# A change to a kernel

A Trainium2 kernel in Tile. Each change is traced through the code before it is run; then its result is given, and at the end why.

## The kernel

This version passes the check below. Parts that the changes do not touch are left out, as marked.

~~~python
from contextlib import ExitStack
import concourse.bass as bass
import concourse.tile as tile
from concourse import mybir
from concourse.bass import ds
from concourse.expressions import smin
from concourse.masks import make_identity
from concourse._compat import with_exitstack
F32 = mybir.dt.float32
BF16 = mybir.dt.bfloat16
I32 = mybir.dt.int32
I16 = mybir.dt.int16
AF = mybir.ActivationFunctionType
ALU = mybir.AluOpType
AX = mybir.AxisListType
PSUM = bass.MemoryType.PSUM
DRAM = bass.MemoryType.DRAM
SP = mybir.EngineType.SP
P = 128
D = 256
R = 8
H = 4
HD = 64
HW = HD + 1
NE = 4
EPS = 1e-5
SLOPE = 0.2
BIG = 1e30
EP = 120
EG = 85
U = 16
CAP = U * P
# ... lines 33 to 39 stand in the diff
C = UG * P
PAD = 19 * P
@with_exitstack
def kernel_body(
    ctx: ExitStack,
    tc: tile.TileContext,
    x: bass.AP,
    src: bass.AP,
    dst: bass.AP,
    edge_type_8: bass.AP,
    conv_w: bass.AP,
    attn_l: bass.AP,
    attn_r: bass.AP,
    h_bias: bass.AP,
    sW1: bass.AP,
    sb1: bass.AP,
    sW2: bass.AP,
    sb2: bass.AP,
    sW3: bass.AP,
    sb3: bass.AP,
    eW1: bass.AP,
    eb1: bass.AP,
    eW2: bass.AP,
    eb2: bass.AP,
    eW3: bass.AP,
    eb3: bass.AP,
    gW: bass.AP,
    gb: bass.AP,
    out: bass.AP,
):
    nc = tc.nc
    N = x.shape[0]
    E = src.shape[0]
    NT = -(-N // P)
# ... lines 74 to 77 left out
    NBLK = -(-(E - CAP) // S)
    NQ = NB
    assert EP * EG * GPP == E and 512 <= N < 32768 and NBLK * S + 64 <= E
    dram = ctx.enter_context(tc.tile_pool(name="dram", bufs=1, space=DRAM))
    feat = dram.tile([N * R, H * HW], F32, name="feat")
    erp_d = dram.tile([N + P, H, 3, R], BF16, name="erp_d")
    xb_d = dram.tile([N + P, D], F32, name="xb_d")
    x1_d = dram.tile([N, D], F32, name="x1_d")
    rec = dram.tile([E + PAD, 4], I32, name="rec")
# ... lines 87 to 93 stand in the diff
    lo_d = dram.tile([KT, P], F32, name="lo_d")
    n_d = dram.tile([KT, P], F32, name="n_d")
    uns_d = dram.tile([EP], F32, name="uns_d")
    mnmx = dram.tile([2, NGRP], F32, name="mnmx")
    lohi_d = dram.tile([NT, 2], I32, name="lohi_d")
    const = ctx.enter_context(tc.tile_pool(name="const", bufs=1))
    ident = const.tile([P, P], F32, name="ident")
    make_identity(nc, ident)
    eps = const.tile([P, 1], F32, name="eps")
    nc.vector.memset(eps, EPS)
    lo_sb = const.tile([1, KT * P], I32, name="lo_sb")
    n_sb = const.tile([1, KT * P], I32, name="n_sb")
    n0_sb = const.tile([1, KT * P], I32, name="n0_sb")
    nbc = const.tile([P, NBLK], F32, name="nbc")
    rowid = const.tile([P, NBLK + 1], F32, name="rowid")
    bad = const.tile([1, 1], I32, name="bad")
    lohi = const.tile([1, NT * 2], I32, name="lohi")
    hb = const.tile([P, D], F32, name="hb")
    def bcast(dst_ap, src_ap, n):
        nc.sync.dma_start(dst_ap, bass.AP(tensor=src_ap.tensor, offset=src_ap.offset, ap=[[0, P], [1, n]]))
    def layernorm(pool, xg, n, name, m=P):
# ... lines 115 to 123 left out
        for t in range(n):
            nc.vector.tensor_scalar(xn[:m, t, :], xg[:m, t, :], mv[:m, t, 0:1], rs[:m, t:t + 1],
                                    op0=ALU.subtract, op1=ALU.mult)
# ... lines 127 to 129 left out
    wf = ctx.enter_context(tc.tile_pool(name="wffn", bufs=1))
# ... lines 131 to 143 left out
    before = wf.tile([P, NE, NE], F32, name="before")
# ... lines 145 to 147 left out
    it8 = wf.tile([P, UL, R], F32, name="it8")
    nc.gpsimd.iota(it8, pattern=[[0, UL], [1, R]], base=0, channel_multiplier=0,
# ... lines 150 to 158 left out
    for i in range(2):
        cf = wf.tile([2 * H, P + 1], F32, name=f"car{i}")
        nc.gpsimd.memset(cf, -BIG)
        carry.append((cf, wf.tile([2 * H, P], F32, name=f"turn{i}")))
    nc.gpsimd.memset(b3, 0.0)
    def expert_weights():
# ... lines 165 to 171 left out
        with nc.allow_non_contiguous_dma(reason="small biases, once"):
# ... lines 173 to 188 left out
    lp = ctx.enter_context(tc.tile_pool(name="lb", bufs=2))
    with ExitStack() as cx:
        wp = cx.enter_context(tc.tile_pool(name="wconv", bufs=1))
        xp = cx.enter_context(tc.tile_pool(name="xa", bufs=2))
        gp = cx.enter_context(tc.tile_pool(name="groups", bufs=1))
# ... lines 194 to 196 left out
        RH = R * H
        NW = RH * HD
        GH = 7
        NG = -(-RH // GH)
        LEAD = 6
        w = wp.tile([P, 2, NW + 2 * RH], F32, name="w")
        featv = feat.rearrange("(n r) f -> n (r f)", r=R)
# ... lines 204 to 209 left out
        def per_rows(q, dram_of, sb_of, store):
            if (q + 1) * T * P <= N:
                d, s = dram_of(q * T * P, T * P).rearrange("(j p) f -> p j f", p=P), sb_of(slice(0, P), slice(0, T))
                nc.sync.dma_start(*((d, s) if store else (s, d)))
                return
            for j in range(min(T, NT - q * T)):
                m = q * T + j
                f = fresh(m) if store else 0
                d, s = dram_of(start(m) + f, P - f), sb_of(slice(f, P), j)
                nc.sync.dma_start(*((d, s) if store else (s, d)))
        def load_x(q):
            if q * T >= NT:
# ... lines 222 to 228 left out
        def residual(q):
            if q * T >= NT:
                return
            xg, n = quad[q], min(T, NT - q * T)
            xb = xp.tile([P, T, D], F32, name="xb")
            nc.gpsimd.tensor_add(xb[:, :n], xg[:, :n], hb[:, None, :].to_broadcast([P, n, D]))
            per_rows(q, lambda r, n: xb_d[r:r + n, :], lambda p, j: xb[p, j], True)
        def norm(m):
            if m >= NT:
# ... lines 238 to 243 left out
        def turn(m, eng):
            if m >= NT:
# ... lines 246 to 252 left out
        def group(m, g, eng):
            t = tiles[m]
            if "fo" not in t:
                t["fo"] = xp.tile([P, RH, HW], F32, name="fo", bufs=LEAD + 1)
            h0, h1 = g * GH, min((g + 1) * GH, RH)
            c0, c1 = h0 * HD, h1 * HD if g < NG - 1 else NW + 2 * RH
            ps = pf.tile([P, 512], F32, name="ps")[:, :c1 - c0]
            for k in range(2):
                nc.tensor.matmul(ps, t["xT"][:, k, :], w[:, k, c0:c1], start=k == 0, stop=k == 1)
            n = (h1 - h0) * HD
            eng(t["fo"][:, h0:h1, :HD], ps[:, :n].rearrange("p (a d) -> p a d", d=HD))
            if g == NG - 1:
# ... lines 265 to 269 left out
                if m == NT - 1:
                    dest_pieces(q, j + 1)
        def store(m, h0=0, h1=RH):
            t, f = tiles[m], fresh(m)
            nc.sync.dma_start(featv[start(m) + f:start(m) + P, h0 * HW:h1 * HW],
                              t["fo"][f:, h0:h1].rearrange("p a d -> p (a d)"))
            q, j = divmod(m, T)
            if j == T - 1 and m < NT - 1:
                dest_pieces(q, j + 1)
        def dest_pieces(q, n):
            er = quad.pop((q, "er"))
            del quad[q]
            erp = xp.tile([P, T, H, 3, R], BF16, name="erp")
# ... lines 283 to 289 left out
        def attention(s, ab):
# ... lines 291 to 294 left out
            nc.vector.tensor_reduce(w[:, k, NW + i * RH + q * 8:NW + i * RH + q * 8 + 8], pr, AX.X, ALU.add)
        def edge_records(cl):
# ... lines 297 to 304 left out
            uns = gp.tile([EP, nch], F32, name="uns")
            ep = cl.enter_context(tc.tile_pool(name="edges", bufs=2))
            for c in range(nch):
                c0 = c * n
                s_sb = ep.tile([EP, n], I32, name="s_sb")
                nc.sync.dma_start(s_sb, srcv[:, c0:c0 + n])
                t_sb = ep.tile([EP, n], I32, name="t_sb")
                nc.sync.dma_start(t_sb, typv[:, c0:c0 + n])
                d_sb = ep.tile([EP, n + 1], I32, name="d_sb")
                if c:
                    nc.sync.dma_start(d_sb, dstv[:, c0 - 1:c0 + n])
                else:
                    nc.vector.memset(d_sb[:, 0:1], -1)
                    nc.sync.dma_start(d_sb[:, 1:], dstv[:, :n])
                    with nc.allow_non_contiguous_dma(reason="one edge of each partition, once"):
                        nc.sync.dma_start(d_sb[1:EP, 0:1], dstv[0:EP - 1, EC - 1:EC])
                yield
                r_sb = ep.tile([EP, n, 4], I32, name="r_sb")
                nc.vector.scalar_tensor_tensor(r_sb[:, :, 0], s_sb, float(R), t_sb, op0=ALU.mult, op1=ALU.add)
# ... lines 324 to 332 left out
                nc.sync.dma_start(recv[:, c0:c0 + n, :], r_sb)
                nc.sync.dma_start(d16v[:, c0:c0 + n], d16)
                yield
                nc.vector.tensor_reduce(uns[:, c:c + 1], dn, AX.X, ALU.max)
                yield
            cl.close()
            pad = gp.tile([P, PAD // P, 4], I32, name="pad")
# ... lines 340 to 342 left out
            padd = gp.tile([P, PAD // P], I16, name="padd")
            nc.gpsimd.memset(padd, -1)
            zx = gp.tile([P, D], F32, name="zx")
# ... lines 346 to 350 left out
            nc.sync.dma_start(erp_d[N:N + P].rearrange("n h k r -> n (h k r)"),
                              zx.bitcast(BF16)[:, :R * 3 * H])
            yield
            WN = 64
            FAR = float(1 << 23)
            dw = gp.tile([P, KT, WN + 1], I32, name="dw")
            nc.gpsimd.memset(dw, -1)
            jj = gp.tile([P, WN], F32, name="jj")
            nc.gpsimd.iota(jj, pattern=[[1, WN]], base=0, channel_multiplier=0,
                           allow_small_or_imprecise_dtypes=True)
            first = gp.tile([P, KT], F32, name="first")
            irow = gp.tile([P, 1], F32, name="irow")
# ... lines 363 to 365 left out
            for k in range(KT):
                nc.vector.tensor_scalar(first[:, k:k + 1], irow, float(S), float(k * P * S), op0=ALU.mult,
                                        op1=ALU.add)
            nc.sync.dma_start(dw[0:1, 0, 1:], dst[0:WN].rearrange("(o c) -> o c", o=1))
            for k in range(KT):
                a = 1 if k == 0 else 0
                n = min(P, NBLK + 1 - k * P)
                nc.sync.dma_start(dw[a:n, k, :],
                                  bass.AP(tensor=dst.tensor, offset=dst.offset + (k * P + a) * S - 1,
                                          ap=[[S, n - a], [1, WN + 1]]))
            before_last = gp.tile([1, 1], I32, name="before_last")
            nc.sync.dma_start(before_last, dst[E - UL * P - 1:E - UL * P].rearrange("(o c) -> o c", o=1))
            yield
            lof = gp.tile([P, 2, KT], F32, name="lof")
            miss = gp.tile([P, KT, WN], F32, name="miss")
            nc.vector.tensor_tensor(miss, dw[:, :, 1:], dw[:, :, :WN], op=ALU.is_equal)
            yield
            for i, v in enumerate((jj[:, None, :].to_broadcast([P, KT, WN]), dw[:, :, 1:])):
                cand = gp.tile([P, KT, WN], F32, name="cand")
                nc.vector.scalar_tensor_tensor(cand, miss, FAR, v, op0=ALU.mult, op1=ALU.add)
                nc.vector.tensor_reduce(lof[:, i, :], cand, AX.X, ALU.min)
                yield
            nc.vector.tensor_add(lof[:, 0, :], lof[:, 0, :], first)
            nc.vector.tensor_scalar_min(lof[:, 0, :], lof[:, 0, :], float(E))
            nc.vector.tensor_scalar(lof[:, 1, :], lof[:, 1, :], 0.0, float(N), op0=ALU.max, op1=ALU.min)
            yield
            lor = gp.tile([1, KT * P], F32, name="lor")
            nr = gp.tile([1, KT * P], F32, name="nr")
            with nc.allow_non_contiguous_dma(reason="first edges and nodes of blocks, once"):
                for i, (t_d, row) in enumerate(((lo_d, lor), (n_d, nr))):
# ... lines 396 to 404 left out
            nc.vector.tensor_scalar_min(n0_sb, nr, float(N - P))
            bcast(nbc, n_d.rearrange("k p -> (k p)"), NBLK)
            yield
            nc.vector.tensor_scalar(rowid[:, :NBLK], nbc, irow, None, op0=ALU.add)
            nc.vector.tensor_scalar_add(rowid[:, NBLK:], irow, float(N - P))
            unm = gp.tile([EP, 1], F32, name="unm")
            nc.vector.tensor_reduce(unm, uns, AX.X, ALU.max)
            yield
            with nc.allow_non_contiguous_dma(reason="one number of each partition, once"):
                nc.sync.dma_start(uns_d.rearrange("(p o) -> p o", o=1), unm)
            yield
            unr = gp.tile([1, EP], F32, name="unr")
            nc.sync.dma_start(unr, uns_d.rearrange("(o p) -> o p", o=1))
            two = gp.tile([1, 5], F32, name="two")
            gap = gp.tile([1, NBLK], F32, name="gap")
            for i, (row, most) in enumerate(((lor, CAP), (nr, P))):
                nc.vector.tensor_sub(gap, row[:, 1:NBLK + 1], row[:, :NBLK])
                nc.vector.tensor_reduce(two[:, i:i + 1], gap, AX.X, ALU.max)
                nc.vector.tensor_scalar(two[:, i:i + 1], two[:, i:i + 1], float(most), None, op0=ALU.is_gt)
                yield
            nc.vector.tensor_scalar(two[:, 2:3], nr[:, NBLK:NBLK + 1], float(N - P), None, op0=ALU.is_lt)
            nc.vector.tensor_scalar(two[:, 3:4], before_last, float(N - P), None, op0=ALU.is_ge)
# ... lines 427 to 438 stand in the diff
            nc.gpsimd.memset(no, -1)
            nc.sync.dma_start(dk_d[NBLK * CAP:].rearrange("(o c) -> o c", o=1), no)
            iu = gp.tile([P, U], F32, name="iu")
            nc.gpsimd.iota(iu, pattern=[[1, U]], base=0, channel_multiplier=0, allow_small_or_imprecise_dtypes=True)
            ra = gp.tile([P, GB, UW], F32, name="ra")
            rb = gp.tile([P, GB, UW], F32, name="rb")
            for r, j in ((ra, 0), (rb, U)):
                nc.gpsimd.memset(r, 0.0)
                nc.gpsimd.memset(r[:, :, j], BIG)
            kp = cl.enter_context(tc.tile_pool(name="places", bufs=2))
            rcs = {}
            def fetch(k):
                if k == len(batches):
                    return
                b0, n = batches[k]
                rc = rcs[k] = kp.tile([P, GB, UW, 4], I32, name="rcb")
                for b in range(n):
                    lo = nc.values_load(lo_sb[0:1, b0 + b:b0 + b + 1], engines={SP}, min_val=0, max_val=E)
                    r = rec[ds(lo, CAP), :].rearrange("(p u) f -> p (u f)", u=U)
                    nc.sync.dma_start(rc[:, b].rearrange("p u f -> p (u f)"),
                                      bass.AP(tensor=r.tensor, offset=r.offset, ap=[[4 * U, P], [1, 4 * UW]]))
            fetch(0)
            for _ in range(6):
                yield
            done = None
            for k, (b0, n) in enumerate(batches):
                fetch(k + 1)
# ... lines 466 to 500 stand in the diff
                nc.gpsimd.memset(of[:, :, WP], -BIG)
                nc.gpsimd.memset(of[:, :, WP + 2 * U - 1], -BIG)
                for i in range(2):
                    nc.gpsimd.tensor_copy(of[:, :, WP + 1 + i * (U - 1):WP + U + i * (U - 1)], pen[:, :, 1:U])
                d16 = kp.tile([P, GB, U], I16, name="d16k")[:, :n]
                nc.gpsimd.tensor_copy(d16, rc[:, :, :U, 1])
                a1 = kp.tile([P, GB, UW], F32, name="a1k", bufs=1)[:, :n]
                a2 = kp.tile([P, GB, UW], F32, name="a2k", bufs=1)[:, :n]
                flat = "p b u -> p (b u)"
                nc.vector.tensor_tensor_scan(a1.rearrange(flat), ra[:, :n].rearrange(flat), pen.rearrange(flat), 0.0,
                                             ALU.add, ALU.min)
                nc.vector.tensor_tensor_scan(a2.rearrange(flat)[:, ::-1], rb[:, :n].rearrange(flat)[:, ::-1],
                                             pen.rearrange(flat)[:, ::-1], 0.0, ALU.add, ALU.min)
# ... lines 514 to 519 stand in the diff
                thr = kp.tile([GB, 2 * P], F32, name="thr")[:n]
                nc.scalar.copy(thr, ps)
                yield
                th = o[:, :, WT:].bitcast(BF16).rearrange("p b (u r) -> p b u r", r=R)
                for b in range(0, n, GB // 2):
                    m = min(n - b, GB // 2)
                    nc.vector.tensor_tensor(th[:, b:b + m], rc[:, b:b + m, :U, 2:3].to_broadcast([P, m, U, R]),
                                            it8[:, None, :U].to_broadcast([P, m, U, R]), op=ALU.is_equal)
                    yield
                def done(o=o, d16=d16, thr=thr, b0=b0, n=n):
# ... lines 530 to 539 stand in the diff
            yield
            exr = gp.tile([1, P], F32, name="exr")
            nc.sync.dma_start(exr, exc_d.rearrange("(o p) -> o p", o=1))
# ... lines 543 to 568 stand in the diff
            rs = xp.tile([P, 1], F32, name="a_rs")
            nc.scalar.activation(rs, eps, AF.Sqrt)
            load_x(0)
            for g in range(4):
                for k in range(2):
                    eng = nc.scalar if (g, k) == (0, 1) else nc.sync
                    eng.dma_start(w[:, k, g * 512:(g + 1) * 512].rearrange("p (a d) -> p a d", d=HD),
                                  conv_w[2 * g:2 * g + 2, :, k * P:(k + 1) * P, :].rearrange("r h p d -> p (r h) d"))
            ab = cl.enter_context(tc.tile_pool(name="attn", bufs=1)).tile([P, 2, NW], F32, name="ab")
            for i, a in enumerate((attn_l, attn_r)):
# ... lines 579 to 584 left out
            lead = min(LEAD, NT)
            for m in range(lead):
                for g in range(NG - 1):
# ... lines 588 to 594 left out
            while slot < 16:
# ... lines 596 to 599 left out
            ahead = first_rows()
            def aside():
                while side:
                    try:
                        next(side[0])
                        return
                    except StopIteration:
                        side.pop(0)
            for m in range(lead):
                group(m, NG - 1, nc.vector.tensor_copy)
                store(m)
                if m == 1:
                    turn(lead, nc.vector.tensor_copy)
                    norm(lead + 1)
            fetched = 0.0
            for m in range(lead, NT - 1):
                for g in range(NG):
                    group(m, g, nc.scalar.copy if g < NG - 2 else nc.vector.tensor_copy)
                    if g == 1:
                        turn(m + 1, nc.vector.tensor_copy)
# ... lines 620 to 629 stand in the diff
                group(NT - 1, g, nc.vector.tensor_copy if g % 2 else nc.scalar.copy)
                if g == NG - 3:
                    store(NT - 1, 0, (NG - 2) * GH)
            store(NT - 1, (NG - 2) * GH)
            while side:
                aside()
            for _ in ahead:
                pass
            cl.close()
    class Experts:
# ... lines 640 to 678 left out
        def gates(self):
# ... lines 680 to 689 left out
            def per_tile(v):
                return v[:, :, None].to_broadcast([M, n, NE])
            self.g, self.gm, self.per_tile = g, gm, per_tile
            def after():
                nc.vector.tensor_add(g, pg, gbb[:M, None, :].to_broadcast([M, n, NE]))
                nc.vector.tensor_reduce(gm, g, AX.X, ALU.max)
# ... lines 696 to 698 left out
        def choose(self):
            pool, g, gm, per_tile, n = self.pool, self.g, self.gm, self.per_tile, self.n
            nc.vector.tensor_reduce(gm, g, AX.X, ALU.add)
            nc.vector.reciprocal(gm, gm)
            nc.vector.tensor_mul(g, g, per_tile(gm))
            gj = g[:, :, None, :].to_broadcast([M, n, NE, NE])
            ge = g[:, :, :, None].to_broadcast([M, n, NE, NE])
# ... lines 706 to 708 left out
            nc.vector.tensor_tensor(eq, gj, ge, op=ALU.is_equal)
            nc.vector.tensor_mul(eq, eq, before[:M, None].to_broadcast([M, n, NE, NE]))
            nc.vector.tensor_add(gt, gt, eq)
            rank = pool.tile([P, T, NE], F32, name="rank")[:M, :n]
            nc.vector.tensor_reduce(rank, gt, AX.X, ALU.add)
# ... lines 714 to 717 left out
            nc.vector.scalar_tensor_tensor(wt, rank, 1.5, g, op0=ALU.is_lt, op1=ALU.mult)
            nc.vector.tensor_reduce(gm, wt, AX.X, ALU.add)
            nc.vector.reciprocal(gm, gm)
            nc.vector.tensor_mul(wt, wt, per_tile(gm))
        def layer(self, o, pairs, bias):
            ps = self.ph.tile([P, TM], F32, name="ph")
            for i, (lhs, rhs) in enumerate(pairs):
# ... lines 725 to 740 left out
        def experts2(self, i):
# ... lines 742 to 751 left out
            nc.scalar.copy(self.wide[:M, i, :self.n], gate[:, :, :, None].to_broadcast([M, self.n, 2, 64]))
# ... lines 753 to 764 left out
        def last(self, t):
            if t == 0:
                self.og = self.pool.tile([P, T, D], F32, name="og")
            tok = slice(t * M, (t + 1) * M)
# ... lines 769 to 777 left out
    with ExitStack() as cx:
        cp = cx.enter_context(tc.tile_pool(name="cb", bufs=1))
        wk = cx.enter_context(tc.tile_pool(name="wk", bufs=2))
# ... lines 781 to 791 left out
        ring = cp.tile([P, RING * U + UL - U, H, HW], F32, name="ft")
# ... lines 793 to 795 left out
        for i, u in enumerate((U, U, UL)):
            fbs.append(cp.tile([P, 2, 3 * H, u], F32, name=f"fb{i}"))
            nc.vector.memset(fbs[i], 0.0)
        blk = {}
        class Block:
            def __init__(self, t):
                self.u = U if t < NBLK else UL
                self.sc = [-(-self.u * c // NCH) for c in range(NCH + 1)]
                self.dw = -(-self.u * P // 48) * 16
                self.dc = [-(-self.u * c // 4) for c in range(5)]
# ... lines 806 to 811 stand in the diff
            s = blk[t] = Block(t)
            cap = s.u * P
            rk = lp.tile([P, WR], I32, name="rk", bufs=5)
            if s.own:
                n = nc.values_load(n_sb[0:1, t:t + 1], engines={SP}, min_val=0, max_val=N)
                d, ep, xb = dk_d[t * CAP:t * CAP + 3 * s.dw], erp_d[ds(n, P)], xb_d[ds(n, P), :]
                nc.sync.dma_start(rk, rk_d[t])
# ... lines 819 to 825 stand in the diff
                nc.sync.dma_start(s.through, bass.AP(tensor=h.tensor, offset=h.offset, ap=[[P, 2], [0, H], [1, P]]))
                s.a12 = rf[:, W1:W1 + 2 * (U + 2)].rearrange("p (i w) -> p i w", i=2)[:, :, :U]
                s.th = rk[:, WT:].bitcast(BF16).rearrange("p (u r) -> p u r", r=R)
            else:
                r, d, ep, xb = rec[E - cap:E, :], dst16[E - cap:E], erp_d[N - P:N], xb_d[N - P:N, :]
                s.rc = rk[:, :(s.u + 1) * 4].rearrange("p (u f) -> p u f", f=4)
                r = r.rearrange("(p u) f -> p (u f)", u=s.u)
                nc.sync.dma_start(rk[:, :(s.u + 1) * 4],
                                  bass.AP(tensor=r.tensor, offset=r.offset, ap=[[4 * s.u, P], [1, 4 * (s.u + 1)]]))
                s.idx = lambda u, v=s.rc: v[:, u, 0:1]
            s.dr = lp.tile([P, 3, DP], I16, name="dr")
            w = s.dw
            nc.sync.dma_start(s.dr[:, :, :w],
                              bass.AP(tensor=d.tensor, offset=d.offset, ap=[[0, P], [w, 3], [1, w]]))
            s.erp = lp.tile([P, H, 3, R], BF16, name="erp")
            nc.sync.dma_start(s.erp, ep)
            s.xt = lp.tile([P, D], F32, name="xt", bufs=5)
# ... lines 843 to 851 stand in the diff
        def flags(t):
            s = blk[t]
            n = s.u
            if s.own:
                nc.scalar.copy(s.pens, s.pen[:, :, None, :].to_broadcast([P, 2, H, n]))
                return
            pen = wk.tile([P, UL + 1], F32, name="pen", bufs=1)
            nc.vector.tensor_scalar_mul(pen, s.rc[:, :, 3], -BIG)
            s.a12 = wk.tile([P, 2, UL], F32, name="a12", bufs=1)
# ... lines 861 to 863 left out
            mid = pen[:, None, 1:n].to_broadcast([P, H, n - 1])
            nc.scalar.copy(s.pens[:, 0, :, 1:], mid)
            nc.scalar.copy(s.pens[:, 1, :, :n - 1], mid)
            s.ends = wk.tile([P, 3 * H], F32, name="ends", bufs=1)
            nc.vector.memset(s.ends, 0.0)
            s.ends2 = wk.tile([P, 3 * H], F32, name="ends2", bufs=1)
            nc.vector.memset(s.ends2, 0.0)
            nc.scalar.copy(s.ends[:, :H], s.a12[:, 0, n - 1:n].to_broadcast([P, H]))
            nc.scalar.copy(s.ends2[:, H:2 * H], s.a12[:, 1, 0:1].to_broadcast([P, H]))
# ... lines 873 to 877 left out
        def flags_across(t):
            s = blk[t]
            if s.own:
                return
            pn = turned_rows("pn", s.ends[:, :2 * H], s.ends2[:, :2 * H])
            s.through = wk.tile([2 * H, P], F32, name="thr", bufs=1)
            nc.scalar.copy(s.through, pn)
        def dest_select(t):
            s = blk[t]
            n = s.u
            ohT = wk.tile([P, 3 * DW], BF16, name="ohT")
            nc.vector.tensor_scalar(ohT[:, :3 * s.dw].rearrange("n (i e) -> n i e", i=3), s.dr[:, :, :s.dw],
                                    rowid[:, t:t + 1], None, op0=ALU.is_equal)
            s.ov = ohT[:, :n * P].rearrange("n (p u) -> n u p", u=n)
            if not s.own:
                s.th = wk.tile([P, UL, R], BF16, name="th", bufs=1)
                nc.vector.tensor_tensor(s.th[:, :n], s.rc[:, :n, 2:3].to_broadcast([P, n, R]), it8[:, :n],
                                        op=ALU.is_equal)
                s.nd = wk.tile([P, UL], F32, name="nd", bufs=1)
                nc.vector.tensor_scalar(s.nd[:, :n], s.rc[:, :n, 1], float(N - P), -1.0,
                                        op0=ALU.subtract, op1=ALU.mult)
        def dest_expand(t, c):
            s = blk[t]
            u0, u1 = s.dc[c], s.dc[c + 1]
            pe = pe_p.tile([P, 5, H * 3, R], F32, name="pe")
# ... lines 903 to 906 left out
        def dest_pick(t, c):
            s = blk[t]
            if c == 0:
                s.e = wk.tile([P, H * UL], F32, name="e")[:, :H * s.u].rearrange("p (h u) -> p h u", h=H)
            u0, u1 = s.dc[c], s.dc[c + 1]
            ere = wk.tile([P, 5, H * 3, R], F32, name="ere")[:, :u1 - u0]
            nc.vector.tensor_mul(ere, s.pe[:, :u1 - u0],
                                 s.th[:, u0:u1, None, :].to_broadcast([P, u1 - u0, H * 3, R]))
            nc.vector.tensor_reduce(s.e[:, :, u0:u1].rearrange("p h u -> p u h"),
                                    ere.rearrange("p u (h k) r -> p u h (k r)", h=H), AX.X, ALU.add)
        def onehot(t, c):
            s = blk[t]
            if c == 0:
                s.oh = wk.tile([P, UL, P], F32, name="oh")
            u0, u1 = s.sc[c], s.sc[c + 1]
# ... lines 922 to 941 stand in the diff
            nc.vector.tensor_tensor_scan(f, pf, e, -BIG, ALU.add, ALU.max)
            nc.vector.tensor_tensor_scan(b[:, ::-1], pb[:, ::-1], e[:, ::-1], -BIG, ALU.add, ALU.max)
        def turn_ends(t):
            s = blk[t]
            rows = s.fb.rearrange("p i h u -> p (i h) u")
            s.t1 = turned_rows("t1", rows[:, :2 * H, s.u - 1], rows[:, 2 * H:4 * H, 0])
        def across(t):
            s = blk[t]
            cf, cb = carry[t % 2]
            nc.vector.tensor_tensor_scan(cf[:, 1:], s.through, s.t1, -BIG, ALU.add, ALU.max)
# ... lines 952 to 955 left out
            s.t2 = ps_p.tile([P, 2, H], F32, name="t2", tag="sm")
            nc.tensor.matmul(s.t2[:, 0, :], cf[:, :P], ident[:2 * H, :H], start=True, stop=True)
            nc.tensor.matmul(s.t2[:, 1, :], cb, ident[:2 * H, H:2 * H], start=True, stop=True)
        def softmax(t):
            s = blk[t]
            at = [P, 2, H, s.u]
            c = wk.tile([P, 2, H * UL], F32, name="c", bufs=1)[:, :, :H * s.u].rearrange("p i (h u) -> p i h u", h=H)
            nc.vector.tensor_add(c, s.t2[:, :, :, None].to_broadcast(at), s.a12[:, :, None, :s.u].to_broadcast(at))
# ... lines 964 to 970 stand in the diff
            nc.scalar.activation(s.p, s.e.rearrange("p h u -> p u h"), AF.Exp)
            nc.scalar.copy(s.ft[:, :, :, HD], s.p)
        def weigh(t, c):
            s = blk[t]
            u0, u1 = s.sc[c], s.sc[c + 1]
            fc = s.ft[:, u0:u1, :, :HD].rearrange("p u h d -> p (u h) d")
            pc = s.p[:, u0:u1, :].rearrange("p u h -> p (u h)")
            nc.vector.tensor_mul(fc, fc, pc[:, :, None].to_broadcast([P, (u1 - u0) * H, HD]))
        def sums(t, c):
            s = blk[t]
            if c == 0:
                s.po = po_p.tile([P, H, HW], F32, name="po")
            for u in range(s.sc[c], s.sc[c + 1]):
                nc.tensor.matmul(s.po.rearrange("n h d -> n (h d)"), s.oh[:, u, :],
                                 s.ft[:, u].rearrange("p h d -> p (h d)"), start=u == 0, stop=u == s.u - 1)
# ... lines 986 to 988 left out
        def put(t, rows_t):
            if t < NBLK:
# ... lines 991 to 994 left out
        def finish(t):
            s = blk[t]
            den = wk.tile([P, H], F32, name="den")
            nc.vector.tensor_scalar_max(den, s.po[:, :, HD], 1e-30)
            nc.vector.reciprocal(den, den)
            s.ho = wk.tile([P, H, HD], F32, name="ho")
            nc.vector.tensor_mul(s.ho, s.po[:, :, :HD], den[:, :, None].to_broadcast([P, H, HD]))
        def residual_sum(t):
            s = blk.pop(t)
            q, j = divmod(t, T)
            n = min(T, NBLK + 1 - q * T)
# ... lines 1006 to 1011 left out
            if j == n - 1:
                todo.extend(groups.pop(q).steps())
        with tc.manual_schedule():
            for t in range(-2, NBLK + 12):
                def at(f, b, *a):
                    if 0 <= b <= NBLK:
                        f(b, *a)
                for c in range(NCH):
                    while late:
                        late.pop()()
                    if c == 0:
                        at(load, t + 2)
                        at(gather, t + 1)
                        at(flags, t + 1)
                    if c == 1:
                        at(flags_across, t + 1)
                    if c == 2:
                        at(turn_ends, t)
                    if c == 3:
                        at(across, t)
                    if c == 4:
                        at(turn_back, t)
                    if c == 5:
                        at(softmax, t)
                        at(exps, t)
                    if c < NCH - 1:
                        at(weigh, t - 1, c + 1)
                    if c < 4:
                        at(dest_pick, t + 1, c)
                    if c == 0:
                        at(residual_sum, t - 2)
                    if c == 1:
                        at(scores, t)
                    if c == 4:
                        at(dest_select, t + 2)
                    if todo:
                        after = todo.pop(0)()
                        if after:
                            late.append(after)
                    if c == 5:
                        at(weigh, t, 0)
                        at(dest_expand, t + 2, 0)
                    if c < 3:
                        at(dest_expand, t + 1, c + 1)
                    at(onehot, t, c)
                    at(sums, t - 1, c)
                    if c == 5:
                        at(finish, t - 1)
            assert not todo and not groups and not late
    again = nc.values_load(bad[0:1, 0:1], min_val=0, max_val=1)
    with tc.tile_pool(name="gr2", bufs=1) as gp, tc.tile_pool(name="ed2", bufs=2) as ep:
        with tc.For_i(0, again):
            mn = gp.tile([EP, GPP], F32, name="mn")
            mx = gp.tile([EP, GPP], F32, name="mx")
            dstv = dst.rearrange("(p c) -> p c", p=EP)
            gs = max(k for k in range(1, 11) if GPP % k == 0)
            for g0 in range(0, GPP, gs):
                c0, n = g0 * EG, gs * EG
                d_sb = ep.tile([EP, n], I32, name="d_sb")
                nc.scalar.dma_start(d_sb, dstv[:, c0:c0 + n])
                dg = d_sb.rearrange("p (g e) -> p g e", e=EG)
                nc.vector.tensor_reduce(mn[:, g0:g0 + gs], dg, AX.X, ALU.min)
                nc.vector.tensor_reduce(mx[:, g0:g0 + gs], dg, AX.X, ALU.max)
# ... lines 1075 to 1078 left out
            GC = NGRP // NP
            ntg = -(-NT // P)
            base = gp.tile([P, ntg], F32, name="base")
            nc.gpsimd.iota(base, pattern=[[P * P, ntg]], base=0, channel_multiplier=P,
                           allow_small_or_imprecise_dtypes=True)
            nc.vector.tensor_scalar_min(base, base, float(N - P))
            top = gp.tile([P, ntg], F32, name="top")
            nc.vector.tensor_scalar_add(top, base, float(P - 1))
            red = gp.tile([P, ntg, 2, NP], F32, name="red")
            for j in range(NP):
# ... lines 1089 to 1097 left out
                for g in range(ntg):
                    hit = ep.tile([P, GC], F32, name="hit")
                    nc.vector.tensor_scalar(hit, mxb, base[:, g:g + 1], None, op0=ALU.is_ge)
                    nc.vector.scalar_tensor_tensor(hit, mnb, top[:, g:g + 1], hit, op0=ALU.is_le, op1=ALU.mult)
                    both = ep.tile([P, 2, GC], F32, name="both")
                    nc.vector.tensor_mul(both, ends, hit[:, None, :].to_broadcast([P, 2, GC]))
                    nc.vector.tensor_reduce(red[:, g, :, j], both, AX.X, ALU.max)
            lh = gp.tile([P, ntg, 2], F32, name="lh")
            nc.vector.tensor_reduce(lh, red, AX.X, ALU.max)
            some = gp.tile([P, ntg], F32, name="some")
            nc.vector.tensor_scalar(some, lh[:, :, 1], 0.0, None, op0=ALU.is_gt)
            lo = gp.tile([P, ntg], F32, name="lo")
            nc.vector.tensor_scalar(lo, lh[:, :, 0], -1.0, float(E), op0=ALU.mult, op1=ALU.add)
            lhi = gp.tile([P, ntg, 2], I32, name="lhi")
            nc.vector.tensor_mul(lhi[:, :, 0], lo, some)
            nc.vector.tensor_copy(lhi[:, :, 1], lh[:, :, 1])
            for g in range(ntg):
                n = min(P, NT - g * P)
                nc.sync.dma_start(lohi_d[g * P:g * P + n, :], lhi[:n, g, :])
            nc.sync.dma_start(lohi, lohi_d.rearrange("(o t) f -> o (t f)", o=1))
    with ExitStack() as cx:
        cp = cx.enter_context(tc.tile_pool(name="cg", bufs=1))
        np_ = cx.enter_context(tc.tile_pool(name="ng", bufs=1))
        lp = cx.enter_context(tc.tile_pool(name="lg", bufs=2))
        wk = cx.enter_context(tc.tile_pool(name="wg", bufs=2))
# ... lines 1123 to 1125 left out
        it8 = cp.tile([P, UG, R], F32, name="it8")
        nc.gpsimd.iota(it8, pattern=[[0, UG], [1, R]], base=0, channel_multiplier=0,
# ... lines 1128 to 1136 left out
        with tc.For_i(0, again * NT) as t:
# ... lines 1138 to 1142 left out
            nc.vector.tensor_scalar_min(tb, step, float(N - P))
            nc.vector.tensor_scalar_add(step, step, float(P))
            colid = np_.tile([P, P], F32, name="colid")
            nc.vector.tensor_scalar(colid, icol, tb, None, op0=ALU.add)
            rowid = np_.tile([P, 1], F32, name="rowid")
            nc.vector.tensor_add(rowid, irow, tb)
            erp = np_.tile([P, H, 3, R], BF16, name="erp")
            nc.sync.dma_start(erp, erp_d[ds(n0, P)])
            er = np_.tile([P, R * H + 1], F32, name="er")
            nc.vector.memset(er, 1.0)
            erv = er[:, :R * H].rearrange("p (r h) -> p h r", h=H)
# ... lines 1154 to 1159 left out
            acc = np_.tile([P, H, HW], F32, name="acc")
            nc.vector.memset(acc, 0.0)
            def loadg(pipe, c):
                e0 = smin(lo + c * C, E)
                rc = pipe.intermediate_tile([P, UG, 4], I32, name="rc")
                nc.sync.dma_start(rc, rec[ds(e0, C), :].rearrange("(p u) f -> p u f", u=UG))
                dr = pipe.intermediate_tile([P, C], I16, name="dr")
                nc.scalar.dma_start(dr, dst16[ds(e0, C)].partition_broadcast(P))
                return rc, dr
            def select(pipe, _c, tiles):
                rc, dr = tiles
                ft = pipe.intermediate_tile([P, UG, H, HW], F32, name="ft")
                for u in range(UG):
                    nc.gpsimd.indirect_dma_start(
                        out=ft[:, u].rearrange("p h d -> p (h d)"), out_offset=None, in_=feat[:, :],
                        in_offset=bass.IndirectOffsetOnAxis(ap=rc[:, u, 0:1], axis=0))
                drv = dr.rearrange("n (p u) -> n u p", u=UG)
                ohT = pipe.intermediate_tile([P, UG, P], F32, name="ohT")
                nc.vector.tensor_scalar(ohT, drv, rowid, None, op0=ALU.is_equal)
                msk = pipe.intermediate_tile([P, UG, P], BF16, name="msk")
                nc.vector.tensor_scalar(msk, drv, rowid, -BIG, op0=ALU.not_equal, op1=ALU.mult)
                oh = pipe.intermediate_tile([P, UG, P], F32, name="oh")
                nc.vector.tensor_tensor(oh, rc[:, :, 1:2].to_broadcast([P, UG, P]),
                                        colid[:, None, :].to_broadcast([P, UG, P]), op=ALU.is_equal)
# ... lines 1184 to 1196 left out
            def attend(_pipe, _c, tiles):
                ft, ohT, msk, oh, e, far = tiles
# ... lines 1199 to 1257 left out
def kernel(**inputs):
# ... lines 1259 to 1265 left out
    for name in _INS:
        a = _np.ascontiguousarray(inputs[name])
        arrays[f"in_{name}_dram"] = a
        args.append(nc.dram_tensor(f"in_{name}_dram", a.shape, _mybir.dt.from_np(a.dtype), kind="ExternalInput").ap())
    shape = inputs["x"].shape
    args.append(nc.dram_tensor("out_0_dram", shape, _mybir.dt.float32, kind="ExternalOutput").ap())
# ... lines 1272 to 1275 left out
~~~

## The check

Each version is built for the chip and then run in the instruction-level simulator with its race detector on. The run must end, and the outputs must be finite and agree with the reference within bounds. A version can fail by a data race, a semaphore race, a deadlock, NaN or inf, wrong values, a read of memory that it has not written, or a refusal by the build. The simulator fills memory that was never written with NaN and refuses most reads of bytes that still belong to an earlier tile. Tile gives a tile its slot at its first write; tiles of one tag take their slots in the order in which the code first writes them, while other ready work may be reordered; a deadlock over slots is found when the kernel is built. The race detector takes semaphore waits and drains, with what follows from them, as order. Queue order serves between TensorE's matmuls and transposes, except in the row-tile case below; on another engine it does not order a compute instruction's write after an earlier compute instruction's read, whatever the distance. It also counts as data races, when nothing orders them, two engines on one PSUM bank and 32-partition quadrant, reads included; two matmuls from different row tiles of one tiling mode into one bank and quadrant; and two Pool instructions in which different Q7 cores both read or both write the same 16 partitions, the cores being counted from each operand's start partition. A wait on an engine's compute instruction covers its earlier compute instructions. Most reads of SBUF or PSUM bytes last written under another tensor's name are refused, padding included.

## Change 1, to the kernel above

~~~diff
--- before.py
+++ after.py
@@ -33,7 +33,7 @@
 S = 2016
 UL = 18
 T = 4
-WI, WD, WA, WP, W1 = 0, U, 2 * U, 3 * U, 5 * U
+WI, WD, WA, WP, W1 = 0, U, 2 * U, 4 * U, 6 * U
 WT = W1 + 2 * (U + 1)
 WR = WT + U * R // 2
 UG = 4
@@ -87,7 +87,9 @@
     dst16 = dram.tile([E + PAD], I16, name="dst16")
     rk_d = dram.tile([NBLK, P, WR], I32, name="rk_d")
     dk_d = dram.tile([NBLK * CAP + 16], I16, name="dk_d")
-    stage = dram.tile([NBLK * P, H * HW], F32, name="stage")
+    NS = 3
+    stages = [dram.tile([-(-n // NS), P, NS * H * HW], F32, name=f"stage{i}")
+              for i, n in enumerate((NBLK, (NBLK + 1) // 2))]
     thr_d = dram.tile([NBLK, 2, P], F32, name="thr_d")
     exc_d = dram.tile([P], F32, name="exc_d")
     KT = -(-(NBLK + 1) // P)
@@ -427,12 +429,17 @@
             yield
             nc.vector.tensor_reduce(two[:, 4:5], unr, AX.X, ALU.max)
             nc.vector.tensor_reduce(bad, two, AX.X, ALU.max)
-        BT = 3 * NT // 4
+        NF = (NBLK, (NBLK + 1) // 2)
+        FIRST = NT * 2 // 3
+        RATE = 1.02 * sum(NF) / (NT - 1 - FIRST)
+        GB = 12
         count = {"ready": 0, "sent": 0}
-        low = gp.tile([P, NBLK], I32, name="low")
-        lowc = gp.tile([P, NBLK], I32, name="lowc")
+        low = [gp.tile([P, n], I32, name=f"low{i}") for i, n in enumerate(NF)]
+        lowc = [gp.tile([P, n], I32, name=f"lowc{i}") for i, n in enumerate(NF)]
+        def rows_there(i, b0):
+            at = b0 - b0 % GB if i == 0 else NBLK + b0 - b0 % (GB // 2)
+            return min(NT - 2, int(FIRST + at / RATE) - 2) * P * R
         def places(cl):
-            GB = 12
             batches = [(b, min(GB, NBLK - b)) for b in range(0, NBLK, GB)]
             UW = U + 1
             no = gp.tile([1, 16], I16, name="no")
@@ -466,35 +473,43 @@
                 rc = rcs.pop(k)[:, :n]
                 o = kp.tile([P, GB, WR], I32, name="rko")[:, :n]
                 of = o.bitcast(F32)
-                key = kp.tile([P, GB, U], F32, name="key", bufs=1)[:, :n]
-                km = kp.tile([P, GB], F32, name="km", bufs=1)[:, :n]
-                x = rc[:, :, :U, :3].rearrange("p b u f -> p b f u")
-                mark = of[:, :, WA:WA + U]
-                nc.vector.scalar_tensor_tensor(key, rc[:, :, :U, 0], float(U),
-                                               iu[:, None, :].to_broadcast([P, n, U]), op0=ALU.mult, op1=ALU.add)
-                nc.vector.tensor_reduce(km, key, AX.X, ALU.min)
-                yield
-                if done:
-                    done()
-                nc.vector.tensor_tensor(mark, key, km[:, :, None].to_broadcast([P, n, U]), op=ALU.is_equal)
-                m3 = mark[:, :, None, :].to_broadcast([P, n, 3, U])
-                t3 = kp.tile([P, GB, 3, U], F32, name="t3", bufs=1)[:, :n]
-                nc.vector.tensor_mul(t3, x, m3)
-                yield
-                for f in range(3):
-                    nc.vector.copy_predicated(x[:, :, f, 1:], o[:, :, WA + 1:WA + U],
-                                              x[:, :, f, 0:1].to_broadcast([P, n, U - 1]))
-                yield
-                with nc.allow_low_precision(reason="integers below 2 ** 24"):
-                    nc.vector.tensor_reduce(x[:, :, :, 0], t3, AX.X, ALU.add)
-                yield
+                nc.gpsimd.memset(o[:, :, WA + U:WA + 2 * U], 0)
+                for i in range(2):
+                    v = rc[:, ::i + 1, i:U]
+                    m, w = (n + i) // (i + 1), U - i
+                    x = v[:, :, :, :3].rearrange("p b u f -> p b f u")
+                    at = slice(WA + i * (U + 1), WA + (i + 1) * U)
+                    mark, marki = of[:, ::i + 1, at], o[:, ::i + 1, at]
+                    key = kp.tile([P, GB, U], F32, name="key", bufs=1)[:, :m, :w]
+                    km = kp.tile([P, GB], F32, name="km", bufs=1)[:, :m]
+                    nc.vector.scalar_tensor_tensor(key, v[:, :, :, 0], float(U),
+                                                   iu[:, None, :w].to_broadcast([P, m, w]), op0=ALU.mult, op1=ALU.add)
+                    nc.vector.tensor_reduce(km, key, AX.X, ALU.min)
+                    yield
+                    if done:
+                        done()
+                        done = None
+                    nc.vector.tensor_tensor(mark, key, km[:, :, None].to_broadcast([P, m, w]), op=ALU.is_equal)
+                    t3 = kp.tile([P, GB, 3, U], F32, name="t3", bufs=1)[:, :m, :, :w]
+                    nc.vector.tensor_mul(t3, x, mark[:, :, None, :].to_broadcast([P, m, 3, w]))
+                    if i == 0:
+                        yield
+                    for f in range(3):
+                        nc.vector.copy_predicated(x[:, :, f, 1:], marki[:, :, 1:],
+                                                  x[:, :, f, 0:1].to_broadcast([P, m, w - 1]))
+                    yield
+                    with nc.allow_low_precision(reason="integers below 2 ** 24"):
+                        nc.vector.tensor_reduce(x[:, :, :, 0], t3, AX.X, ALU.add)
+                    if i == 0:
+                        yield
                 nc.vector.scalar_tensor_tensor(of[:, :, WD:WD + U], rc[:, :, :U, 1], -1.0,
                                                nbc[:, b0:b0 + n, None].to_broadcast([P, n, U]),
                                                op0=ALU.mult, op1=ALU.add)
-                nc.gpsimd.tensor_copy(low[:, b0:b0 + n], rc[:, :, 0, 0])
-                nc.gpsimd.tensor_scalar_min(lowc[:, b0:b0 + n], rc[:, :, 0, 0], float(BT * P * R - 1))
+                for i, (c0, m, v) in enumerate(((b0, n, rc[:, :, 0, 0]), (b0 // 2, (n + 1) // 2, rc[:, ::2, 1, 0]))):
+                    most = rows_there(i, c0)
+                    nc.gpsimd.tensor_scalar_add(low[i][:, c0:c0 + m], v, float(-most))
+                    nc.gpsimd.tensor_scalar_min(lowc[i][:, c0:c0 + m], v, float(most - 1))
                 nc.gpsimd.tensor_copy(o[:, :, WI:WI + U], rc[:, :, :U, 0])
-                count["ready"] = b0 + n
                 pen = kp.tile([P, GB, UW], F32, name="penk", bufs=1)[:, :n]
                 nc.vector.tensor_scalar_mul(pen, rc[:, :, :, 3], -BIG)
                 yield
@@ -514,6 +529,7 @@
                 yield
                 nc.gpsimd.tensor_copy(of[:, :, W1:W1 + UW], a1)
                 nc.gpsimd.tensor_copy(of[:, :, W1 + UW:W1 + 2 * UW], a2)
+                count["ready"] = b0 + n
                 ps = pf.tile([P, 512], F32, name="ps")[:n, :2 * P]
                 nc.tensor.transpose(ps[:, :P], a1[:, :, U - 1], ident)
                 nc.tensor.matmul(ps[:, P:], a2[:, :, 1], turned, start=True, stop=True)
@@ -530,10 +546,15 @@
                     nc.sync.dma_start(thr_d[b0:b0 + n].rearrange("b i p -> b (i p)"), thr)
                     nc.sync.dma_start(rk_d[b0:b0 + n].rearrange("b p w -> p b w"), o)
                     nc.sync.dma_start(dk_d[b0 * CAP:(b0 + n) * CAP].rearrange("(b p u) -> p b u", p=P, u=U), d16)
+                count["ready"] = b0 + n
+            count["ready"] = sum(NF) + 1
             yield
             done()
             exc = gp.tile([P, 1], F32, name="exc")
-            nc.vector.tensor_reduce(exc, low, AX.X, ALU.max)
+            exc2 = gp.tile([P, 2], F32, name="exc2")
+            for i in range(2):
+                nc.vector.tensor_reduce(exc2[:, i:i + 1], low[i], AX.X, ALU.max)
+            nc.vector.tensor_reduce(exc, exc2, AX.X, ALU.max)
             yield
             with nc.allow_non_contiguous_dma(reason="one number of each partition, once"):
                 nc.sync.dma_start(exc_d.rearrange("(p o) -> p o", o=1), exc)
@@ -543,26 +564,29 @@
             yield
             both = gp.tile([1, 2], F32, name="both")
             nc.vector.tensor_reduce(both[:, 0:1], exr, AX.X, ALU.max)
-            nc.vector.tensor_scalar(both[:, 0:1], both[:, 0:1], float(BT * P * R), None, op0=ALU.is_ge)
+            nc.vector.tensor_scalar(both[:, 0:1], both[:, 0:1], 0.0, None, op0=ALU.is_ge)
             nc.vector.tensor_copy(both[:, 1:2], bad)
             nc.vector.tensor_reduce(bad, both, AX.X, ALU.max)
         def first_rows():
-            n, kept = 3, []
+            kept = []
             fp = cl.enter_context(tc.tile_pool(name="first", bufs=3))
-            def keep(b0, m, fr):
-                nc.sync.dma_start(stage[b0 * P:(b0 + m) * P, :].rearrange("(b p) f -> p b f", p=P), fr[:, :m])
-            for b0 in range(0, NBLK, n):
-                m = min(n, NBLK - b0)
-                fr = fp.tile([P, n, H * HW], F32, name="fr")
-                for b in range(m):
-                    nc.gpsimd.indirect_dma_start(
-                        out=fr[:, b], out_offset=None, in_=feat[0:BT * P * R, :],
-                        in_offset=bass.IndirectOffsetOnAxis(ap=lowc[:, b0 + b:b0 + b + 1], axis=0))
-                    if b == n // 2 and kept:
-                        keep(*kept.pop())
-                    count["sent"] += 1
-                    yield
-                kept.append((b0, m, fr))
+            def keep(i, b0, m, fr):
+                nc.sync.dma_start(stages[i][b0 // NS, :, :m * H * HW], fr[:, :m].rearrange("p b f -> p (b f)"))
+            for i, n in enumerate(NF):
+                for b0 in range(0, n, NS):
+                    m = min(NS, n - b0)
+                    fr = fp.tile([P, NS, H * HW], F32, name="fr")
+                    for b in range(m):
+                        nc.gpsimd.indirect_dma_start(
+                            out=fr[:, b], out_offset=None, in_=feat[0:rows_there(i, b0 + b), :],
+                            in_offset=bass.IndirectOffsetOnAxis(ap=lowc[i][:, b0 + b:b0 + b + 1], axis=0))
+                        if b == NS // 2 and kept:
+                            keep(*kept.pop())
+                        count["sent"] += 1
+                        yield
+                    while kept:
+                        keep(*kept.pop(0))
+                    kept.append((i, b0, m, fr))
             while kept:
                 keep(*kept.pop(0))
         with tc.manual_schedule():
@@ -620,10 +644,10 @@
                         norm(m + 2)
                     if g == 2 or g == 4 and len(side) < 3:
                         aside()
-                    if m >= BT + 2:
-                        fetched = min(fetched + 1.03 * NBLK / ((NT - BT - 2) * NG), 3)
+                    if m >= FIRST:
+                        fetched = min(fetched + RATE / NG, 3)
                         while fetched >= 1 and count["sent"] < count["ready"]:
-                            next(ahead)
+                            next(ahead, None)
                             fetched -= 1
                 store(m)
             for g in (NG - 1, *range(NG - 1)):
@@ -806,6 +830,7 @@
                 at = t % RING * U
                 self.ft = ring[:, at:at + self.u]
                 self.own = t < NBLK
+                self.early = 2 - t % 2 if self.own else 0
                 self.pens = pens[t % 2 if t < NBLK else 2]
                 self.fb = fbs[t % 2 if t < NBLK else 2]
         def load(t):
@@ -819,7 +844,7 @@
                 rf = rk.bitcast(F32)
                 s.idx = lambda u, v=rk: v[:, WI + u:WI + u + 1]
                 s.nd = rf[:, WD:WD + U]
-                s.mark, s.marki = rf[:, WA:WA + U], rk[:, WA:WA + U]
+                s.marks = rk[:, WA:WA + 2 * U].rearrange("p (i u) -> p i u", i=2)
                 s.pen = rf[:, WP:WP + 2 * U].rearrange("p (i u) -> p i u", i=2)
                 s.through = lp.tile([2 * H, P], F32, name="through", bufs=3)
                 h = thr_d[t]
@@ -843,9 +868,11 @@
             nc.sync.dma_start(s.xt, xb)
         def gather(t):
             s = blk[t]
-            if s.own:
-                nc.sync.dma_start(s.ft[:, 0].rearrange("p h d -> p (h d)"), stage[t * P:(t + 1) * P, :])
-            for u in range(1 if s.own else 0, s.u):
+            for i in range(s.early):
+                b = t >> i
+                f = b % NS * H * HW
+                nc.sync.dma_start(s.ft[:, i].rearrange("p h d -> p (h d)"), stages[i][b // NS, :, f:f + H * HW])
+            for u in range(s.early, s.u):
                 nc.gpsimd.indirect_dma_start(
                     out=s.ft[:, u].rearrange("p h d -> p (h d)"), out_offset=None, in_=feat[:, :],
                     in_offset=bass.IndirectOffsetOnAxis(ap=s.idx(u), axis=0))
@@ -922,20 +949,22 @@
             for u in range(u0, u1):
                 nc.scalar.activation(s.oh[:, u, :], icol, AF.Abs, bias=s.nd[:, u:u + 1])
             nc.scalar.activation(s.oh[:, u0:u1], s.oh[:, u0:u1], AF.Relu, bias=1.0, scale=-1.0)
-        def exchange(s, x):
-            if not s.own:
+        def exchange(s, x, i):
+            if i >= s.early:
                 return
-            m = wk.tile([P, H, U], F32, name="m", bufs=1)
-            nc.vector.tensor_mul(m, x, s.mark[:, None, :].to_broadcast([P, H, U]))
-            at = [P, H, U - 1]
-            nc.vector.copy_predicated(x[:, :, 1:], s.marki[:, None, 1:].to_broadcast(at),
-                                      x[:, :, 0:1].to_broadcast(at))
+            m = wk.tile([P, H, U], F32, name="m", bufs=1)[:, :, i:]
+            x = x[:, :, i:]
+            mark = s.marks[:, i, None, i:]
+            nc.vector.tensor_mul(m, x, mark.bitcast(F32).to_broadcast([P, H, U - i]))
+            at = [P, H, U - 1 - i]
+            nc.vector.copy_predicated(x[:, :, 1:], mark[:, :, 1:].to_broadcast(at), x[:, :, 0:1].to_broadcast(at))
             nc.vector.tensor_reduce(x[:, :, 0], m, AX.X, ALU.add)
         def scores(t):
             s = blk[t]
             nc.vector.tensor_add(s.e, s.e, s.ft[:, :, :, HD].rearrange("p u h -> p h u"))
             nc.vector.scalar_tensor_tensor(s.e, s.e, SLOPE, s.e, op0=ALU.mult, op1=ALU.max)
-            exchange(s, s.e)
+            exchange(s, s.e, 1)
+            exchange(s, s.e, 0)
             flat = "p h u -> p (h u)"
             e, f, b = (v.rearrange(flat) for v in (s.e, s.fb[:, 0, :H], s.fb[:, 1, :H]))
             pf, pb = (s.pens[:, i].rearrange(flat) for i in range(2))
@@ -964,7 +993,8 @@
             nc.vector.tensor_max(c, c, s.fb[:, :, :H])
             nc.vector.tensor_max(c[:, 0], c[:, 0], c[:, 1])
             nc.vector.tensor_sub(s.e, s.e, c[:, 0])
-            exchange(s, s.e)
+            exchange(s, s.e, 0)
+            exchange(s, s.e, 1)
         def exps(t):
             s = blk[t]
             s.p = pp_p.tile([P, UL, H], F32, name="p")[:, :s.u]
~~~

### Trace

1. Hunks in order.
- Offsets: `WP, W1` move to 64 and 96. The mark area is `WA`=32..63, `WT`=130, `WR`=194 (was 178).
- `stage` becomes two DRAM tiles `stages[i]` of [ceil(n/3), 128, 780].
- `NF`, `FIRST`, `RATE`, `GB`=12, `low[i]`, `lowc[i]`, `rows_there`.
- `places`: Pool memset of `o[48:64]`. The swap runs twice, i=1 on even blocks over slots 1..15. The tags `key`, `km` and `t3` keep bufs=1.
- `low` now holds v−most. `count["ready"]` moves later and gains a final value.
- `exc2`, threshold 0.
- `first_rows`: two passes, pool "first" with bufs=3.
- Pacing from `FIRST`, `next(ahead, None)`.
- `early`, `s.marks`, `gather`, `exchange(s, x, i)`.

2. Sizes. The reference shapes are left out, so N, NT and NBLK stay symbolic. Batches start at multiples of 12, so `::2` inside a batch selects globally even blocks. That matches `early = 2 - t % 2` and `b = t >> 1`.

3. Shapes for i=1.
- n=12: m=13//2=6, and `rc[:, ::2]` has 6 blocks. For n=7: m=4, with 4 blocks. For even n, (n+1)//2=n/2.
- `at = slice(32+17, 64)` gives 49..63, 15 wide, and w=15.
- `low[1]` columns run from b0//2 to b0//2+(n+1)//2. The last batch ends at (NBLK+1)//2, so every column is written.

4. Who writes `o` before `rk_d` reads it whole?
- WI 0..15 and WD 16..31 are written.
- Mark 0 covers 32..47. The memset covers 48..63 for all n blocks, then is_equal overwrites 49..63 on even blocks.
- Pen covers 64, 65..79, 80..94 and 95. a1/a2 cover 96..129, th 130..193.
- The memset on Pool and the later VectorE write overlap on one tile, and Tile tracks that as write-after-write. The buffer has no gap.

5. Slots and `done`.
- "rko" has 2 slots. The memset is now the first write of `o` for batch k, and it precedes `done()` of batch k−1. It needs the slot of batch k−2, whose `done()` was emitted during batch k−1.
- `done = None` stops a second call, and `def done` rebinds it each batch.
- `key` at i=1 waits for the i=0 is_equal, which was emitted earlier. `t3` at i=1 waits for the i=0 reduce, also earlier. No cycle forms.

6. Swap values. Pass 0 puts the smallest row in slot 0. Pass 1 works on slots 1..15, with key row·16+iu, unique because iu<16.
- `t3` is taken before the predicated copy, and the reduce then fills the first slot.
- Field 3, the run flags, stays unswapped in both passes. `low`, WD, WI, d16 and th are taken after both swaps.
- The permutation is swap0 then swap1. `scores` undoes it with exchange 1 then 0, and `softmax` reapplies 0 then 1, which is the correct order.
- `s.marks[:, 1, None, 1:]` is words 49..63, the ones written. Odd blocks return at `i >= s.early`.

7. Are `lowc` columns emitted before their gather?
- Within batches, ready ≤ b0+n ≤ NBLK is set after the `lowc` writes.
- Pass 1 of `first_rows` begins at sent=NBLK and needs ready>NBLK. That happens only after the loop, with `sum(NF)+1`, when all `lowc[1]` are written.
- Once sent equals sum(NF), the while condition stays true and `next(ahead, None)` returns None. `fetched -= 1` ends the loop.
- The drain `for _ in ahead` follows `while side`.

8. Are the `feat` rows written when the gather is emitted? The gather with index `at` reads tiles below int(FIRST+at/RATE)−2.
- `fetched` grows by RATE per tile from m=FIRST and is only ever capped. So sent during tile m is at most RATE·(m−FIRST+1).
- Gather number s needs s+1 ≤ RATE·(m−FIRST+1), so m > FIRST−1+s/RATE. With at ≤ s, int(FIRST+at/RATE) ≤ m+1 at most.
- The bound is therefore at most m−1 tiles, while stores through tile m−1 have been emitted. That leaves at least one tile of margin.
- For i=1, s = NBLK+column, and `at` rounds down to the batch start c0, a multiple of 6. This is the same value used for `most`.
- The cap NT−2 keeps the read below (NT−2)·128 < N nodes. Tile sees the range `feat[0:rows_there]` and orders the read after those stores.
- Indices are clamped to most−1, so they stay in bounds.

9. Tag "fr", 3 slots.
- At b==1 the previous tile is stored. A group with m=1 never reaches b==1, and the new `while kept` flushes it after the group.
- At most two tiles await `keep` when a third is first written. The slot taken belongs to group g−3, stored long before.
- `keep` writes `:m*260` columns. `gather` reads column b%3 only for b<n, which was written.

10. Values when a clamp bites. `low` = v−most ≥ 0 sets `bad`, and the `For_i(0, again)` path recomputes the output. With the second minimum of 16 rows against about 2/3 or more of the nodes, either outcome gives correct values.
- Pad records in the last block come from lines left out.
- `low` is I32 and may be negative. The max reduces into the F32 `exc2`, with magnitudes below N·8 < 2^18, so it is exact.

11. Legality.
- `tensor_scalar_add` on Pool has SBUF operands at partition 0, so each Q7 core touches its own 16 partitions.
- `copy_predicated` gets an I32 mask `mark[:, :, 1:]`. The operands are 3-D in the free dims at most, and strided views only step within a partition.
- The `exc2` reduces use max, so no low-precision accumulation occurs.

12. Space.
- "rko" grows by 2×12×16×4 = 1536 B.
- `low` and `lowc` grow by 2×(NBLK+1)//2×4 B, and `rk` by 5×64 = 320 B. "fr" is unchanged.
- The totals cannot be formed, because several pools are left out. The growth is about 2 to 4 KiB and remains a residual risk.

13. `gather` writes ring slots 0 and 1 from SP DMAs and the remaining slots from Pool. These are disjoint slices, and Tile tracks reuse of the ring across blocks.

14. Weighing. No fault was followed to a failure. The riskiest new access is the early gather from `feat[0:rows_there(i, b0 + b), :]`. It is closed by the `- 2` in `rows_there` together with the pacing `fetched + RATE / NG`. SBUF space is the remaining uncertainty. The version is expected to pass.

Verdict before the run: it passes the check (chance of passing: 72 in 100).

### Result

The version passed the check. It also gave the right result on a Trainium2 chip.

## Why change 1 passed

A near version read memory that it had not written, or went out of bounds:

~~~text
RuntimeError: Attempt to read data for sbuf tensor rko_4025 (id: 708) accessed memory that's potentially conflicting with
  - ab_170 (line 600, id: 44)
  - d_sb_2324 (line 315, id: 450)
  - r_sb_2369 (line 324, id: 459)
  - t_sb_2548 (line 313, id: 491)
  - d_sb_2550 (line 315, 
~~~

From that version to this one:

~~~diff
--- before.py
+++ after.py
@@ -474,4 +474,5 @@
                 o = kp.tile([P, GB, WR], I32, name="rko")[:, :n]
                 of = o.bitcast(F32)
+                nc.gpsimd.memset(o[:, :, WA + U:WA + 2 * U], 0)
                 for i in range(2):
                     v = rc[:, ::i + 1, i:U]
~~~

The weak place was the record tile `rko`, which `done` copies whole: `nc.sync.dma_start(rk_d[b0:b0 + n].rearrange("b p w -> p b w"), o)`. The change widens the mark area to words 32..63. The first is_equal fills 32..47 on every block. The second writes `slice(WA + i * (U + 1), WA + (i + 1) * U)`, words 49..63, and only on the even blocks taken by `::i + 1`. That leaves word 48 of even blocks and words 48..63 of odd blocks to `nc.gpsimd.memset(o[:, :, WA + U:WA + 2 * U], 0)`.

The near version lacks that line. Its message reports a read of `rko_4025` over bytes still belonging to earlier tiles (`ab_170`, `d_sb_2324`, `r_sb_2369`). The message names no instruction; the reader is likely that DMA. The deciding rule is the check's, shown in the message: most reads of bytes last written under another tile's name are refused, this one among them. The earlier kernel has the same DMA, but its mark area was 16 words, all written by one is_equal.

By the code, `exchange` never uses those words: it slices `s.marks[:, i, None, i:]` and returns at `i >= s.early`. Stale bytes there would likely be harmless on a chip (not run).

The trace in hindsight. Step 4 decided it: it listed the writers of all 194 words of `o` and found the memset covering 48..63. Step 14 ranked the early `feat` gather riskiest, while the near version broke at step 4's place.

Step 13 is false in "writes ring slots 0 and 1 from SP DMAs": that holds for even own blocks; odd blocks have `early` = 1 and gather slot 1 on Pool, and the last block has 0.

Step 8 rested on `start` and `fresh`, left out. Step 10 rested on the partly left-out fallback. Step 12's "2 to 4 KiB" was a guess without NBLK. The result settles that SBUF space suffices; it does not show whether `bad` was set.

To carry over. When a change widens a packed record tile that a DMA copies whole, and the new field is written on a strided subset or a shorter slice, list the writer of every word for each kind of block, including words that no later computation uses.
